# A change to a kernel

A Trainium2 kernel in Tile. Each change is traced through the code before it is run; then its result is given, and at the end why.

## The inputs

From the reference program:

~~~python
kernel_name = 'mk_decoder_postln_d1_seqx_r4_3c0ffb'
~~~

The reference program's inputs, by name, type and shape:

~~~text
x: float32 [16, 512, 256]
ctx_512: float32 [16, 64, 128]
L0_attn_pre_norm_w: float32 [256]
L0_attn_in_proj_w: float32 [768, 256]
L0_attn_short_w: float32 [768, 1, 3]
L0_attn_short_b: float32 [768]
L0_attn_log_poles: float32 [256, 16, 1]
L0_attn_residues: float32 [256, 16]
L0_attn_D_skip: float32 [256]
L0_attn_out_proj_w: float32 [256, 256]
L0_attn_post_norm_w: float32 [256]
L0_attn_l1_w: float32 [672, 256]
L0_attn_l2_w: float32 [672, 256]
L0_attn_l3_w: float32 [256, 672]
L0_xattn_Wk: float32 [256, 256]
L0_xattn_bk: float32 [256]
L0_xattn_Wq: float32 [256, 256]
L0_xattn_bq: float32 [256]
L0_xattn_Wv: float32 [256, 256]
L0_xattn_bv: float32 [256]
L0_xattn_Wck: float32 [128, 256]
L0_xattn_bck: float32 [256]
L0_xattn_Wcq: float32 [256, 256]
L0_xattn_bcq: float32 [256]
L0_xattn_Wcv: float32 [128, 256]
L0_xattn_bcv: float32 [256]
L0_xattn_Wp: float32 [256, 256]
L0_xattn_bp: float32 [256]
L0_ffn_U1: float32 [256, 64]
L0_ffn_V1: float32 [64, 1024]
L0_ffn_b1: float32 [1024]
L0_ffn_U2: float32 [1024, 64]
L0_ffn_V2: float32 [64, 256]
L0_ffn_b2: float32 [256]
~~~

## The kernel

This version passes the check below. Parts that the changes do not touch are left out, as marked.

~~~python
from contextlib import ExitStack
import concourse.bass as bass
import concourse.tile as tile
from concourse import mybir
from concourse._compat import with_exitstack
from concourse.masks import make_identity
F32 = mybir.dt.float32
I32 = mybir.dt.int32
AF = mybir.ActivationFunctionType
ALU = mybir.AluOpType
AX = mybir.AxisListType
PSUM = bass.MemoryType.PSUM
DRAM = bass.MemoryType.DRAM
P = 128
NEG = -1.0e30
HEADS = 16
HD = 16
SLOT = 32
VS = 17
VA = HEADS * VS + SLOT - VS + 1
HOLD = 1
FULL = (P, P)
SLOT_OF = (1, 0, 2, 3)
class Buf:
    def __init__(self, cls):
        self.cls, self.seen, self.left, self.slot, self.t = cls, [], 0, None, None
class View(Buf):
    def __init__(self, cls, shape):
        self.shape, self.tile_ = shape, None
        super().__init__(cls)
    @property
    def t(self):
        return self.shape(self.tile_)
    @t.setter
    def t(self, tile_):
        self.tile_ = tile_
class Op:
    def __init__(self, n, engines, cost, lat, prio, fn):
        self.n, self.engines, self.cost, self.lat, self.prio, self.fn = n, engines, cost, lat, prio, fn
        self.deps, self.users, self.bufs = set(), [], []
        self.ready, self.start, self.end, self.engine = 0.0, None, None, None
        self.tiling, self.urgent = FULL, False
# ... lines 43 to 50 stand in the diff
        o.tiling, o.urgent = tiling, urgent
        self.ops.append(o)
        o.deps.update(after)
        o.bufs.extend(holds)
        for items, writes in ((r, False), (w, True)):
            for item in items:
                b, part = item if isinstance(item, tuple) else (item, None)
                for p2, o2, w2 in b.seen:
                    if (writes or w2) and o2 is not o and (part is None or p2 is None or part == p2):
                        o.deps.add(o2)
                b.seen.append((part, o, writes))
# ... lines 62 to 68 stand in the diff
        if o.urgent or o.tiling == FULL:
            return 0
        return self.HOLD if tiling == FULL else -self.STAY / 2
    def schedule(self):
        import heapq
        for o in self.ops:
            for d in o.deps:
                d.users.append(o)
            for b in o.bufs:
                b.left += 1
        waits = {o: len(o.deps) for o in self.ops}
        free = {c: [(0.0, n) for n in range(len(ts))] for c, ts in self.tiles.items()}
# ... lines 81 to 83 left out
        tiling = FULL
# ... lines 85 to 97 left out
        while left:
# ... lines 99 to 102 left out
            for e in self.ENGINES:
# ... lines 104 to 106 left out
                while cand[e]:
# ... lines 108 to 112 left out
                    if chosen is not None and o.prio - self.STAY >= rank:
                        break
                    if o.ready <= now and startable(o, now):
                        rank_ = o.prio + (self.change(o, tiling) if e == "PE" else 0)
                        if chosen is None or rank_ < rank:
                            chosen, rank = o, rank_
                        if e != "PE":
# ... lines 120 to 127 left out
                if e == "PE" and o.tiling != tiling:
                    o.empty = self.EMPTY[tiling[1]]
                    tiling = o.tiling
# ... lines 131 to 133 left out
                o.end = until[e] + o.lat
# ... lines 135 to 147 left out
                for u in o.users:
                    waits[u] -= 1
                    u.ready = max(u.ready, o.end if u.engines == [e] and not o.lat else o.end + self.CROSS)
# ... lines 151 to 153 left out
    def emit(self):
        for o in self.schedule():
            for b in o.bufs:
                b.t = self.tiles[b.cls][b.slot[1]]
            o.fn(o.engine)
@with_exitstack
def decoder_layer(
    ctx: ExitStack,
    tc: tile.TileContext,
    x: bass.AP,
    cross: bass.AP,
    pre_w: bass.AP,
    in_wT: bass.AP,
    conv_w: bass.AP,
    conv_b: bass.AP,
    poles: bass.AP,
    resid: bass.AP,
    skip: bass.AP,
    out_wT: bass.AP,
    post_w: bass.AP,
    l1T: bass.AP,
    l2T: bass.AP,
    l3T: bass.AP,
    wq: bass.AP,
    bq: bass.AP,
    wk: bass.AP,
    bk: bass.AP,
    wv: bass.AP,
    bv: bass.AP,
    wcq: bass.AP,
    bcq: bass.AP,
    wck: bass.AP,
    bck: bass.AP,
    wcv: bass.AP,
    bcv: bass.AP,
    wp: bass.AP,
    bp: bass.AP,
    u1: bass.AP,
    v1: bass.AP,
    b1: bass.AP,
    u2: bass.AP,
    v2: bass.AP,
    b2: bass.AP,
    out: bass.AP,
):
    nc = tc.nc
    B, T, D = x.shape
    TC, CC = cross.shape[1:]
    KD = D // P
    NT = T // P
    NZ = 3 * KD
    NS = poles.shape[2]
# ... lines 206 to 208 left out
    RANK, DFF = v1.shape
    NH = DFF // P
    G = HEADS * SLOT // P
    HPG = HEADS // G
    assert T == 512 and D == 256 and TC == 64 and CC == P and B <= 32 and FE == P // NT
    const = ctx.enter_context(tc.tile_pool(name="const", bufs=1))
    dram = ctx.enter_context(tc.tile_pool(name="dram", bufs=1, space=DRAM))
    ident = const.tile([P, P], F32, name="ident")
    make_identity(nc, ident)
    mask_qk = const.tile([P, P], F32, name="mask_qk")
    nc.gpsimd.memset(mask_qk, 0.0)
    nc.gpsimd.affine_select(
        out=mask_qk, in_=mask_qk, compare_op=ALU.is_ge, fill=NEG, base=0,
        pattern=[[-1, P]], channel_multiplier=1,
# ... lines 223 to 230 stand in the diff
        return [home.tile(shape, F32, name=f"{name}{k}") for k in range(n)]
    def pe(n):
        return 0.005 + 0.00167 * n
    def tiled(n):
        return 0.005 + 0.00167 * n
    def dve(n):
        return 0.16 + n / 960.0
    def act(n, bias=False):
        return 0.18 + n / 1200.0 + (0.12 if bias else 0.0)
    def pool_(n):
        return 0.2 + n / 470.0
    TR = 0.44
    ROWS4, ROWS2, COLS4, COLS2, BOTH = (SLOT, P), (P // 2, P), (P, SLOT), (P, P // 2), (P // 2, SLOT)
    def copy(e, dst, src):
        if e == "DVE":
            nc.vector.tensor_copy(dst, src)
        else:
            nc.scalar.copy(dst, src)
    def rsqrt_op(small, col, scl, eps, prio, cs=slice(0, NT)):
        def fn(e):
            st = small.t[:, cs, :]
            nc.gpsimd.tensor_scalar(st[:, :, 8:9], st[:, :, col : col + 1], scl, eps, ALU.mult, ALU.add)
            nc.gpsimd.tensor_tensor(st[:, :, 8:9], st[:, :, 8:9], mhalf[:, cs].unsqueeze(2), ALU.pow)
        plan.op("POOL", 1.4, fn, prio, r=[small], w=[(small, "r")])
    def rms_ops(x, prio):
        sq, junk = Buf("small"), Buf("junk")
        for c in range(NT):
            plan.op(
                "ACT", act(D) + 0.2,
                lambda e, c=c: nc.scalar.activation(
                    junk.t, x.t[:, c, :], AF.Square, accum_out=sq.t[:, c, 0:1]
                ),
                prio, r=[(x, c)], w=[(sq, c), junk],
# ... lines 264 to 277 stand in the diff
            ps = Buf("mm")
            def tr(e, k=k, ps=ps):
                for c in range(NT):
                    nc.tensor.transpose(ps.t[:, bass.ts(c, P)], view(src.t)[:, c, bass.ts(k, P)], ident)
            plan.op("PE", TR, tr, prio, r=[src], w=[ps])
            plan.op(
                "ACT DVE", (act(T), dve(T)), lambda e, k=k, ps=ps: copy(e, dst.t[:, k, :], ps.t), prio,
                r=[ps], w=[(dst, k)],
            )
        return dst
    R8 = 8
    NR = D // HPG
    with ExitStack() as front:
        fp_ = front.enter_context(tc.tile_pool(name="front", bufs=1))
# ... lines 292 to 304 stand in the diff
        inw = fp_.tile([P, KD, 3 * D], F32, name="inw")
        prew = fp_.tile([P, KD], F32, name="prew")
        cw = fp_.tile([P, NZ, 3], F32, name="cw")
        cb = fp_.tile([P, NZ], F32, name="cb")
        xv = fp_.tile([P, D, NT * B], F32, name="xv")
        lprow = dram.tile([D, NS], F32, name="lprow")
        near = fp_.tile([P, (D + 1) * NS], F32, name="near")
        nc.gpsimd.memset(near[:, D * NS :], 0.0)
# ... lines 313 to 334 stand in the diff
        XV, HPAD, NEAR, INW, CW, LP, W = (Buf("none") for _ in range(7))
        pool["none"] = [None] * 7
        marks = []
        def at_seq(b):
            return marks[b : b + 1] if b >= 0 else ()
        def load_in(dst, src, prio, w, after=()):
            plan.op("SP", 0.4, lambda e: nc.sync.dma_start(out=dst, in_=src), prio, w=w, lat=4.0, after=after)
        def project(b):
            pr = b * 100
            x_ = View("x", lambda t: t.rearrange("p (c d) -> p c d", c=NT))
            plan.op(
                "SP", 0.4,
                lambda e: nc.sync.dma_start(out=x_.t, in_=x[b].rearrange("(c p) d -> p c d", p=P)), pr - 1000,
                w=[x_], lat=4.0, after=at_seq(b - 3),
            )
            if b == 0:
                load_in(prew, pre_w, -900, [(INW, "p")])
                for k in range(KD):
                    load_in(inw[:, k, :], in_wT[bass.ts(k, P), :], -900, [(INW, k)])
                load_in(cw, conv_w, -890, [(CW, 0)])
                load_in(cb, conv_b, -890, [(CW, 1)])
                for k in range(KD):
                    plan.op(
                        "DVE", 0.9,
                        lambda e, k=k: nc.vector.tensor_scalar(
                            inw[:, k, :], inw[:, k, :], prew[:, k : k + 1], None, ALU.mult
                        ),
# ... lines 362 to 368 stand in the diff
            for m in (2, 4, 3, 5, 0, 1):
                ps, t = Buf("mm"), Buf("row")
                def mm(e, m=m, ps=ps):
                    for k in range(KD):
# ... lines 373 to 379 stand in the diff
                        t.t, ps.t, AF.Identity, bias=cb[:, m : m + 1], scale=cw[:, m, 2:3]
                    ),
                    pr + 10, r=[ps, CW], w=[t],
                )
                for lag in (1, 2):
                    plan.op(
                        "DVE", dve(T) + 0.05,
                        lambda e, m=m, lag=lag, ps=ps, t=t: nc.vector.scalar_tensor_tensor(
                            t.t[:, lag:], ps.t[:, 0 : T - lag], cw[:, m, 2 - lag : 3 - lag], t.t[:, lag:],
                            ALU.mult, ALU.add,
                        ),
                        pr + 10, r=[ps], w=[t],
                    )
                zs[m] = t
                if m < KD:
                    plan.op(
                        "SP", 0.4,
                        lambda e, m=m, t=t: nc.sync.dma_start(out=gates[b][:, bass.ts(m, T)], in_=t.t), pr,
                        r=[t], lat=3.0,
                    )
            for k in range(KD):
                plan.op(
                    "POOL", 1.3,
                    lambda e, a=zs[KD + k], c=zs[2 * KD + k]: nc.gpsimd.tensor_tensor(a.t, a.t, c.t, ALU.mult),
                    pr, r=[zs[2 * KD + k]], w=[zs[KD + k]],
                )
            for k in range(KD):
# ... lines 407 to 410 left out
                plan.op("PE", TR, tr, pr, r=[zs[KD + k]], w=[ps])
                plan.op(
                    "ACT DVE", (1.04, 1.04),
                    lambda e, k=k, ps=ps: copy(
                        e, xv[:, bass.ts(k, P), b :: B].rearrange("p d j -> p j d"),
                        ps.t.rearrange("p (j d) -> p j d", j=NT),
                    ),
                    pr, r=[ps], w=[(XV, (b, k))],
                )
        for b in range(B):
            project(b)
        for k, (dst, src) in enumerate(((lp, poles), (rs, resid))):
            load_in(dst[:, :, 0:NS], src, 100 + k, [(LP, k)], at_seq(0))
        load_in(sk, skip, 102, [(LP, 2)], at_seq(0))
        load_in(lprow.rearrange("(k p) n -> p k n", p=P), poles, 110, [(NEAR, "row")], at_seq(1))
        plan.op(
            "SP", 0.4,
            lambda e: nc.sync.dma_start(
                out=near[:, 0 : D * NS],
                in_=lprow.rearrange("d n -> (d n)").unsqueeze(0).to_broadcast([P, D * NS]),
            ),
            110, r=[(NEAR, "row")], w=[(NEAR, n) for n in range(8)], lat=9.0,
        )
        ps = Buf("mm")
        def turn_poles(e, ps=ps):
            for n, src in enumerate((lp, rs)):
                for c in range(HPG):
                    cols = ident.rearrange("p (q c r) -> p q c r", c=HPG, r=R8)[:, :, c, :]
                    for k in range(KD):
                        nc.tensor.matmul(
                            ps.t[bass.ts(c, SLOT), bass.ts(n * KD + k, NR // KD)], src[:, k, :], cols,
                            start=True, stop=True,
                        )
        plan.op("PE", 1.5, turn_poles, 170, r=[LP], w=[ps])
        for n, t in enumerate((lpT, rsT)):
            plan.op(
                "DVE", 0.25, lambda e, n=n, t=t, ps=ps: nc.vector.tensor_copy(t, ps.t[:, bass.ts(n, NR)]), 170,
                r=[ps], w=[(LP, f"T{n}")],
            )
        for k in range(KD):
            h = Buf("h")
            for n in range(NS):
                ee = Buf("e")
                plan.op(
                    "ACT", 0.36,
                    lambda e, k=k, n=n, ee=ee: nc.scalar.activation(
                        ee.t, steps, AF.Exp, scale=lp[:, k, n : n + 1]
                    ),
                    160, r=[(LP, 0)], w=[ee],
# ... lines 460 to 472 stand in the diff
                r=[h], w=[(HPAD, k)], lat=3.0,
            )
        plan.op(
            "SP", 0.4, lambda e: nc.sync.dma_start(out=hpad[D : D + 1, :], in_=zero_row), 160, w=[(HPAD, KD)],
            lat=3.0,
        )
        for n in range(8):
            plan.op(
                "ACT", 0.75,
                lambda e, n=n: nc.scalar.activation(
                    near[:, bass.ts(n, T)], near[:, bass.ts(n, T)], AF.Exp, scale=back
# ... lines 484 to 587 stand in the diff
                for par in range(2):
# ... lines 589 to 598 stand in the diff
        parts_ = [0]
        def fetch(dst, src):
            parts_[0] += 1
            n = parts_[0]
            load_in(dst, src, 450, [(W, n)], at_seq(min(2 + n // 4, B - 2)))
        def load(src, shape, name):
            t = weights.tile(shape, F32, name=name)
            fetch(t, src)
            return t
        def rows(src, name):
            return load(src.rearrange("(k p) f -> p k f", p=P), [P, src.shape[0] // P, src.shape[1]], name)
        def heads_in(src, kk, dst):
            flat = Buf("row")
            parts_[0] += 1
            n = parts_[0]
            plan.op(
                "SP", 0.4, lambda e: nc.sync.dma_start(out=flat.t, in_=src[bass.ts(kk, P), :]), 450, w=[flat],
                lat=4.0, after=at_seq(2 + n // 4),
            )
            plan.op(
                "POOL", 0.8,
                lambda e: nc.gpsimd.tensor_copy(
                    dst, flat.t.rearrange("p (h s) -> p h s", s=SLOT)[:, :, 1 : 1 + HD]
# ... lines 622 to 624 left out
        def slotted(parts, k, name):
            t = weights.tile([P, k, HEADS, SLOT], F32, name=name)
            if len(parts) == 1:
                nc.gpsimd.memset(t, 0.0)
            for src, at in parts:
                for kk in range(k):
                    heads_in(src, kk, t[:, kk, :, at : at + HD])
            return t.rearrange("p k h s -> p k (h s)")
        def slotted_bias(parts, name):
            t = weights.tile([P, G], F32, name=name)
            nc.gpsimd.memset(t, 0.0)
            for src, at in parts:
                for r in range(HPG):
                    rows_at = r * SLOT + at
                    fetch(t[rows_at : rows_at + HD, :], src[r * SLOT + 1 : r * SLOT + 1 + HD, :])
# ... lines 640 to 648 left out
        for n in range(2):
            for r in range(HPG):
                at = n * HPG * HD + r * HD
                fetch(bk_s[at : at + HD, :], bk[r * SLOT + 1 : r * SLOT + 1 + HD, n::2])
# ... lines 653 to 660 left out
        for k in range(KD):
            for wt in (w_l1, w_l2):
                plan.op(
                    "POOL", 2.0,
                    lambda e, k=k, wt=wt: nc.gpsimd.tensor_scalar(
                        wt[:, k, :], wt[:, k, :], postw[:, k : k + 1], None, ALU.mult
# ... lines 667 to 673 left out
        for n in range(2):
            half = bass.ts(n, RANK)
# ... lines 676 to 683 left out
        for par in range(2):
# ... lines 685 to 694 left out
        for n, src in enumerate((bv, bcv)):
# ... lines 696 to 702 left out
        bvb, ps = Buf("row"), Buf("mm")
        plan.op(
            "DVE", 0.4,
            lambda e: nc.vector.tensor_copy(
                bvb.t[:, 0 : KD * P].rearrange("p (k n) -> p k n", k=KD),
                bvt[:, 0, :].unsqueeze(2).to_broadcast([P, KD, P]),
# ... lines 709 to 716 left out
        plan.op("PE", 0.9, bias_mm, 900, r=[W, bvb], w=[ps])
        plan.op(
            "DVE", 0.4, lambda e: nc.vector.tensor_tensor(bias_p, ps.t[:, 0:D], bias_p, ALU.add), 900, r=[ps, W]
        )
        ctxT = weights.tile([CC, B * TC], F32, name="ctxT")
        cflat = cross.rearrange("b k c -> (b k) c")
        for n in range(B * TC // P):
            ct, ps_ = Buf("row"), Buf("mm")
            plan.op(
                "SP", 0.4, lambda e, n=n, ct=ct: nc.sync.dma_start(out=ct.t[:, 0:CC], in_=cflat[bass.ts(n, P), :]),
                900, w=[ct], lat=3.0, after=at_seq(4 + n),
            )
            plan.op(
                "PE", 0.15, lambda e, ct=ct, ps_=ps_: nc.tensor.transpose(ps_.t[:, 0:CC], ct.t[:, 0:CC], ident),
                900, r=[ct], w=[ps_],
            )
            plan.op(
                "ACT DVE", (0.3, 0.3), lambda e, n=n, ps_=ps_: copy(e, ctxT[:, bass.ts(n, P)], ps_.t[:, 0:CC]), 900,
# ... lines 735 to 739 left out
    psum = ctx.enter_context(tc.tile_pool(name="ps", bufs=1, space=PSUM, reuse_waits="tile"))
    scale = 1.0 / float(HD) ** 0.5
    pool = {
        "scores": tiles(psum, "scores", 1, [P, HPG, T]),
        "av": tiles(psum, "av", 1, [P, T]),
        "mm": tiles(psum, "mm", 3, [P, T]),
        "xt": tiles(kept, "xt", 5, [P, NT, D]),
        "yt": tiles(kept, "yt", 1, [P, KD, T]),
        "gate": tiles(kept, "gate", 1, [P, KD * T]),
        "y1": tiles(kept, "y1", 1, [P, NT, D]),
        "xT": tiles(kept, "xT", 3, [P, KD, T]),
        "gT": tiles(kept, "gT", 1, [P, NF, T]),
        "gE": tiles(kept, "gE", 1, [P, P]),
        "row": tiles(kept, "row", 6, [P, T]),
        "q": tiles(kept, "q", 11, [P, T]),
        "keys": tiles(kept, "keys", 5, [P, TC + T]),
        "kcs": tiles(kept, "kcs", 2, [P, 2, G, TC]),
        "ctx2": tiles(kept, "ctx2", 2, [CC, 2, TC]),
        "va": tiles(kept, "va", 2, [P, NT, VA]),
        "vc": tiles(kept, "vc", 2, [P, HEADS // 2, SLOT]),
        "maxes": tiles(kept, "maxes", 2, [P, NT, HPG, SLOT]),
        "ex": tiles(kept, "ex", 3, [P, HPG * T]),
        "nd": tiles(kept, "nd", 3, [P, 2, T]),
        "sums": tiles(kept, "sums", 2, [P // 2, P]),
        "dn": tiles(dram, "dn", 2, [2 * HPG, SLOT, 2, T]),
        "di": tiles(dram, "di", 2, [2 * HPG, 2, T]),
        "dk": tiles(dram, "dk", 2, [2 * HPG, SLOT, T]),
        "junk": tiles(kept, "junk", 1, [P, D]),
        "small": tiles(kept, "small", 8, [P, NT, 10]),
    }
    for t in pool["va"]:
        nc.gpsimd.memset(t, 0.0)
        nc.gpsimd.memset(t[:, :, 0 : HEADS * VS : VS], 1.0)
    for t in pool["vc"]:
        nc.gpsimd.memset(t, 0.0)
        nc.gpsimd.memset(t[:, :, 0:1], 1.0)
    for par in range(2):
        fixed = pool["row"][par]
        nc.gpsimd.memset(fixed, 0.0)
        nc.vector.tensor_scalar(fixed, fixed, first_rows[par], None, ALU.add)
        for t in pool["dk"]:
# ... lines 781 to 787 stand in the diff
    gelus_pe = [[] for _ in range(B + 3)]
    exps_pe = [[] for _ in range(B + 3)]
    def layernorm_ops(x, prio, at_once=NT):
        for c0 in range(0, NT, at_once):
            small, cs = Buf("small"), slice(c0, c0 + at_once)
            for c in range(c0, c0 + at_once):
                def stats(e, c=c, small=small):
                    nc.vector.bn_stats(small.t[:, c, 0:6], x.t[:, c, :])
                    nc.vector.bn_aggr(small.t[:, c, 6:8], small.t[:, c, 0:6])
                plan.op("DVE", 0.6, stats, prio, r=[(x, c)], w=[(small, c)])
            rsqrt_op(small, 7, 1.0, 1e-5, prio, cs)
            def shift(e, small=small, cs=cs):
                st = small.t[:, cs, :]
                nc.gpsimd.tensor_scalar(st[:, :, 9:10], st[:, :, 6:7], -1.0, None, ALU.mult)
                nc.gpsimd.tensor_tensor(st[:, :, 9:10], st[:, :, 9:10], st[:, :, 8:9], ALU.mult)
            plan.op("POOL", 0.5, shift, prio, w=[small])
            for c in range(c0, c0 + at_once):
                def norm(e, c=c, small=small):
                    st = small.t
                    nc.scalar.activation(
                        x.t[:, c, :], x.t[:, c, :], AF.Identity, bias=st[:, c, 9:10], scale=st[:, c, 8:9]
                    )
                plan.op("ACT", act(D, True) + 0.05, norm, prio, r=[small], w=[(x, c)])
    def to_tokens(xT, w, res, prio):
        for cp in range(NT // 2):
            ps = Buf("mm")
            for cc in range(2):
                for k in range(KD):
                    def mm(e, cp=cp, cc=cc, k=k, ps=ps):
                        nc.tensor.matmul(
                            ps.t[:, bass.ts(cc, D)], xT.t[:, k, bass.ts(2 * cp + cc, P)], w[:, k, :],
                            start=(k == 0), stop=(k == KD - 1),
                        )
                    plan.op("PE", pe(D), mm, prio, r=[xT], w=[ps])
            add_op(ps, res, res, cp, prio)
    def add_op(ps, src, dst, cp, prio):
        def fn(e):
            sl = slice(2 * cp, 2 * cp + 2)
            nc.vector.tensor_tensor(
                dst.t[:, sl, :], ps.t.rearrange("p (c d) -> p c d", c=2), src.t[:, sl, :], ALU.add
            )
        w = [(dst, 2 * cp), (dst, 2 * cp + 1)]
        plan.op("DVE", dve(T), fn, prio, r=[ps] + ([] if src is dst else [src]), w=w)
    def add_row(x, row, prio):
        def fn(e):
            nc.gpsimd.tensor_tensor(x.t, x.t, row.unsqueeze(1).to_broadcast([P, NT, D]), ALU.add)
        plan.op("POOL", pool_(NT * D), fn, prio, w=[x])
    def first_block(b, after):
# ... lines 836 to 851 stand in the diff
            plan.op(
                "POOL", pool_(T),
                lambda e, k=k: nc.gpsimd.tensor_tensor(
                    yt.t[:, k, :], yt.t[:, k, :], gate.t[:, bass.ts(k, T)], ALU.mult
                ),
                p0 - 100, r=[gate], w=[(yt, k)],
            )
        y1 = Buf("y1")
        for cp in range(NT // 2):
            ps = Buf("mm")
            for cc in range(2):
                for k in range(KD):
                    def outp(e, cp=cp, cc=cc, k=k, ps=ps):
                        nc.tensor.matmul(
                            ps.t[:, bass.ts(cc, D)], yt.t[:, k, bass.ts(2 * cp + cc, P)], outw[:, k, :],
                            start=(k == 0), stop=(k == KD - 1),
                        )
                    plan.op("PE", pe(D), outp, p0, r=[(yt, k)], w=[ps], after=after)
            add_op(ps, x_, y1, cp, p0)
        sq = rms_ops(y1, p0)
        for cp in range(NT // 2):
            sl = slice(2 * cp, 2 * cp + 2)
            plan.op(
                "POOL", pool_(T),
                lambda e, sl=sl: nc.gpsimd.tensor_tensor(x_.t[:, sl, :], x_.t[:, sl, :], y1.t[:, sl, :], ALU.add),
                p0, r=[(y1, 2 * cp), (y1, 2 * cp + 1)], w=[(x_, 2 * cp), (x_, 2 * cp + 1)],
            )
        scale_ops(y1, sq, p0, "ACT")
        zT = transposed(y1, lambda t: t, p0)
        gT = Buf("gT")
        for f in range(NF):
            halves = []
            for w in (w_l1, w_l2):
                ps = Buf("mm")
                for k in range(KD):
# ... lines 887 to 890 left out
                    gelus_pe[b].append(plan.op("PE", pe(T), mm, p1 - k, r=[(zT, k)], w=[ps]))
                    if f == HOLD:
# ... lines 893 to 895 left out
            ge = Buf("row")
# ... lines 897 to 901 left out
            plan.op(
                "DVE", dve(T),
                lambda e, f=f, pb=pb, ge=ge: nc.vector.tensor_tensor(
                    gT.t[:, f, :], pb.t, ge.t, ALU.mult
# ... lines 906 to 908 left out
        ps, ge, gE = Buf("mm"), Buf("row"), Buf("gE")
        def mm_e(e, ps=ps):
# ... lines 911 to 917 left out
        gelus_pe[b].append(plan.op("PE", 0.88, mm_e, p1, r=[zT], w=[ps], tiling=COLS4))
# ... lines 919 to 923 left out
        plan.op(
            "DVE", dve(P),
            lambda e, ps=ps, ge=ge: nc.vector.tensor_tensor(gE.t, ps.t[:, P : 2 * P], ge.t[:, 0:P], ALU.mult), p1,
            r=[ps, ge], w=[gE],
        )
        for cp in range(NT // 2):
# ... lines 930 to 943 left out
    def attention(b, x_):
        p0, p1, p3 = (b - 1) * 1000 + 600, b * 1000, (b + 1) * 1000 + 250
        xT = transposed(x_, lambda t: t, p0)
# ... lines 947 to 970 left out
        if b % 2 == 0:
# ... lines 972 to 980 left out
            plan.op(
# ... lines 982 to 986 left out
                p0, r=[ps], w=[kcs_of[-1]],
            )
        kcs = kcs_of[-1]
        twice, ps = Buf("ctx2"), Buf("mm")
# ... lines 991 to 1004 left out
        for half in range(2):
            part = bass.ts(half, TC)
            plan.op(
                "ACT DVE", (act(P), dve(P)),
                lambda e, half=half, part=part, ps=ps: copy(
# ... lines 1010 to 1026 left out
        def quotients(src, dst, written, heads, prio):
            ysb, ps, rd = Buf("row"), Buf("mm"), Buf("small")
            plan.op("ACT DVE", (act(T), dve(T)), lambda e: copy(e, ysb.t, src.t), prio, r=[src], w=[ysb])
            def turn(e):
# ... lines 1031 to 1069 left out
        def maxima(g):
            if g % 2 == 0:
                mxs[g] = mxs[g + 1] = Buf("maxes")
            q, kk, mx, par = qs[g], keys[g], mxs[g], g % 2
            ps_ = p1+10*g-50
            for use in (((1, TC), (0, TC)), ((2, TC), (3, None)), ((3, 0),)):
# ... lines 1076 to 1083 left out
                def mm(e, use=use, sc=sc):
                    at = 0
# ... lines 1086 to 1095 left out
                def mx_op(e, use=use, sc=sc):
# ... lines 1097 to 1103 left out
                    else:
                        at = (TC if i == 2 else 0) + i * P
# ... lines 1106 to 1121 left out
        def shifted(g):
# ... lines 1123 to 1127 left out
            for gg in range(g, g + 2):
                q = qs[gg]
                qas[gg], cqas[gg] = Buf("q"), Buf("q")
                for row, dst in ((self_rows[gg % 2], qas[gg]), (cross_rows[gg % 2], cqas[gg])):
                    plan.op(
                        "DVE", dve(T) + 0.05,
                        lambda e, row=row, dst=dst, q=q: nc.vector.scalar_tensor_tensor(
# ... lines 1135 to 1138 left out
        def sums(g0):
# ... lines 1140 to 1147 left out
            for uses in fills:
                sc, ex = Buf("scores"), Buf("ex")
                kqs = {g: (keys[g], qas[g]) for g, _ in uses}
                def mm(e, uses=uses, sc=sc):
                    at = 0
# ... lines 1153 to 1161 left out
                    "PE", sum(tiled(T - j * P) for _, j in uses), mm, p1 + 13,
# ... lines 1163 to 1171 left out
                at = 0
                for g, j in uses:
                    n = T - j * P
                    plan.op(
                        "POOL", 0.65,
                        lambda e, ex=ex, at=at: nc.gpsimd.affine_select(
                            out=ex.t.rearrange("p (r n) -> p r n", r=HPG)[:, :, at : at + P],
                            in_=ex.t.rearrange("p (r n) -> p r n", r=HPG)[:, :, at : at + P],
                            compare_op=ALU.is_ge, fill=0.0, base=0,
                            pattern=[[0, HPG], [1, P]], channel_multiplier=-1,
# ... lines 1182 to 1213 left out
                "PE", tiled(T) + 0.05, cm, p1 + 13, r=[kcs, cqas[g], cqas[g + 1]], w=[sc], tiling=(SLOT, P // 2),
# ... lines 1215 to 1223 left out
        def cross_sums(g):
            ex, pb_ = exc[g], p1 + 10 * g + 30
            cavs = [Buf("mm"), Buf("mm")]
            def cwm(e):
                for r in range(HPG):
                    for half in range(2):
                        part = bass.ts(half, TC)
# ... lines 1231 to 1234 left out
            plan.op("PE", tiled(T) + 0.05, cwm, pb_ - 6, r=[vc, ex], w=cavs, tiling=BOTH)
# ... lines 1236 to 1326 left out
    def ffn(b, x_):
        last = b == B - 1
        window, before = B + 1 if last else min(b + 3, B), len(x_.seen)
# ... lines 1330 to 1334 left out
        ps, pT = Buf("mm"), Buf("row")
# ... lines 1336 to 1341 left out
        for fp in range(NH // 2):
            hp = [Buf("mm"), Buf("mm")]
            def hm(e, fp=fp, hp=hp):
                for s in range(2):
                    half = bass.ts(s, RANK)
                    nc.tensor.matmul(hp[s].t, v1_s[half, bass.ts(fp, P)], pT.t[half, :], start=True, stop=True)
            gelus_pe[window].append(plan.op("PE", tiled(T), hm, p3, r=[pT], w=hp, tiling=ROWS2))
# ... lines 1349 to 1364 left out
            plan.op("PE", tiled(T), qm, p3 - 1, r=hT, w=[acc], tiling=COLS2)
        qT = Buf("row")
        plan.op("ACT DVE", (act(T), dve(T)), lambda e: copy(e, qT.t, acc.t), p3, r=[acc], w=[qT])
        for cp in range(NT // 2):
# ... lines 1369 to 1388 left out
    for b in range(B):
        x_ = first_block(b, begun)
# ... lines 1391 to 1416 left out
def kernel(**inputs):
# ... lines 1418 to 1421 left out
    at = {k[len("L0_attn_"):]: v for k, v in a.items() if k.startswith("L0_attn_")}
# ... lines 1423 to 1476 left out
~~~

## The check

Each version is built for the chip and then run in the instruction-level simulator with its race detector on. The run must end, and the outputs must be finite and agree with the reference within bounds. A version can fail by a data race, a semaphore race, a deadlock, NaN or inf, wrong values, a read of memory that it has not written, or a refusal by the build. The simulator fills memory that was never written with NaN and refuses most reads of bytes that still belong to an earlier tile. Tile gives a tile its slot at its first write; tiles of one tag take their slots in the order in which the code first writes them, while other ready work may be reordered; a deadlock over slots is found when the kernel is built.

## Change 1, to the kernel above

~~~diff
--- before.py
+++ after.py
@@ -43,8 +43,9 @@
 class Plan:
     ENGINES = ("PE", "DVE", "ACT", "POOL", "SP")
     CROSS = 0.18
-    def __init__(self, tiles):
+    def __init__(self, tiles, hold=0, stay=0):
         self.tiles, self.ops = tiles, []
+        self.HOLD, self.STAY = hold, stay
     EMPTY = {P: 0.215, P // 2: 0.16, P // 4: 0.145}
     def op(self, engines, cost, fn, prio, r=(), w=(), lat=0.0, after=(), tiling=FULL, urgent=False, holds=()):
         o = Op(len(self.ops), engines.split(), cost, lat, prio, fn)
@@ -62,7 +63,6 @@
                 if b not in o.bufs:
                     o.bufs.append(b)
         return o
-    HOLD, STAY = 1000, 1000
     def change(self, o, tiling):
         if o.tiling == tiling:
             return -self.STAY if tiling != FULL else 0
@@ -223,8 +223,9 @@
     )
     mhalf = const.tile([P, NT], F32, name="mhalf")
     nc.gpsimd.memset(mhalf, -0.5)
-    hpad = dram.tile([D + 1, P], F32, name="hpad")
-    yconv = dram.tile([NT, B, D, P], F32, name="yconv")
+    HB = P // 2
+    hpad = dram.tile([D + 1, HB], F32, name="hpad")
+    yconv = dram.tile([2, NT, B, D, HB], F32, name="yconv")
     gates = dram.tile([B, P, KD * T], F32, name="gates")
     weights = ctx.enter_context(tc.tile_pool(name="weights", bufs=1))
     def tiles(home, name, n, shape):
@@ -264,14 +265,14 @@
             )
         rsqrt_op(sq, 0, 1.0 / D, 1e-6, prio)
         return sq
-    def scale_ops(x, sq, prio, on="DVE"):
+    def scale_ops(x, sq, prio, on):
         for c in range(NT):
             def fn(e, c=c):
-                if e == "DVE":
-                    nc.vector.tensor_scalar(x.t[:, c, :], x.t[:, c, :], sq.t[:, c, 8:9], None, ALU.mult)
+                if e == "POOL":
+                    nc.gpsimd.tensor_scalar(x.t[:, c, :], x.t[:, c, :], sq.t[:, c, 8:9], None, ALU.mult)
                 else:
                     nc.scalar.activation(x.t[:, c, :], x.t[:, c, :], AF.Copy, scale=sq.t[:, c, 8:9])
-            plan.op(on, 0.4 if on == "DVE" else act(D, True), fn, prio, r=[sq], w=[(x, c)])
+            plan.op(on, pool_(D) if on == "POOL" else act(D, True), fn, prio, r=[sq], w=[(x, c)])
     def transposed(src, view, prio, dst=None):
         dst = dst or Buf("xT")
         for k in range(KD):
@@ -292,13 +293,14 @@
         fps = front.enter_context(tc.tile_pool(name="psf", bufs=1, space=PSUM))
         pool = {
             "mm": tiles(fps, "fmm", 8, [P, T]),
-            "x": tiles(fp_, "fx", 11, [P, R8 * P]),
-            "row": tiles(fp_, "frow", 9, [P, T]),
-            "state": tiles(fp_, "state", 2, [P, R8, HPG * B]),
+            "x": tiles(fp_, "fx", 10, [P, R8 * P]),
+            "row": tiles(fp_, "frow", 8, [P, T]),
+            "state": tiles(fp_, "state", 2, [P, R8, 2 * NT * B]),
+            "far": tiles(fp_, "far", 2, [P, R8, HB]),
             "small": tiles(fp_, "fsmall", 4, [P, NT, 10]),
             "junk": tiles(fp_, "fjunk", 1, [P, D]),
-            "h": tiles(fp_, "h", 1, [P, P]),
-            "e": tiles(fp_, "e", 2, [P, P]),
+            "h": tiles(fp_, "h", 1, [P, HB]),
+            "e": tiles(fp_, "e", 2, [P, HB]),
             "tmp": tiles(fp_, "tmp", 1, [P, R8, B]),
         }
         plan = Plan(pool)
@@ -313,22 +315,33 @@
         lp = fp_.tile([P, KD, SLOT], F32, name="lp")
         rs = fp_.tile([P, KD, SLOT], F32, name="rs")
         sk = fp_.tile([P, KD], F32, name="sk")
-        zero_row = fp_.tile([1, P], F32, name="zero_row")
+        zero_row = fp_.tile([1, HB], F32, name="zero_row")
         nc.gpsimd.memset(zero_row, 0.0)
         nc.gpsimd.memset(lp, 0.0)
         nc.gpsimd.memset(rs, 0.0)
         lpT = fp_.tile([P, NR], F32, name="lpT")
         rsT = fp_.tile([P, NR], F32, name="rsT")
         aT = fp_.tile([P, NR], F32, name="aT")
-        ramp_i = fp_.tile([P, P], I32, name="ramp_i")
-        steps = fp_.tile([P, P], F32, name="steps")
-        ramp = fp_.tile([P, P], F32, name="ramp")
+        ramp_i = fp_.tile([P, HB], I32, name="ramp_i")
+        steps = fp_.tile([P, HB], F32, name="steps")
+        ramp = fp_.tile([P, HB], F32, name="ramp")
+        tri = fp_.tile([P, HB], F32, name="tri")
+        nc.gpsimd.memset(tri, 1.0)
+        for n in range(2):
+            half = bass.ts(n, HB)
+            nc.gpsimd.affine_select(
+                out=tri[half, :], in_=tri[half, :], compare_op=ALU.is_ge, fill=0.0, base=HB - 1,
+                pattern=[[-1, HB]], channel_multiplier=-1,
+            )
         back = fp_.tile([P, 1], F32, name="back")
-        nc.gpsimd.iota(ramp_i, pattern=[[-1, P]], base=P - 1, channel_multiplier=0)
+        nc.gpsimd.iota(ramp_i, pattern=[[-1, HB]], base=HB - 1, channel_multiplier=0)
         nc.vector.tensor_copy(steps, ramp_i)
         nc.vector.tensor_scalar(ramp, steps, 1.0, None, ALU.add)
         back_i = fp_.tile([P, 1], I32, name="back_i")
-        nc.gpsimd.iota(back_i, pattern=[[0, 1]], base=P - 1, channel_multiplier=-1)
+        for n in range(2):
+            nc.gpsimd.iota(
+                back_i[bass.ts(n, HB), :], pattern=[[0, 1]], base=HB - 1, channel_multiplier=-1
+            )
         nc.vector.tensor_copy(back, back_i)
         for t in pool["state"]:
             nc.gpsimd.memset(t[:, :, 0:B], 0.0)
@@ -362,7 +375,7 @@
                         -900, r=[(INW, "p")], w=[(INW, k)],
                     )
             sq = rms_ops(x_, pr - 120)
-            scale_ops(x_, sq, pr - 120)
+            scale_ops(x_, sq, pr - 120, "POOL")
             xT = transposed(x_, lambda t: t, pr - 120, View("x", lambda t: t.rearrange("p (k n) -> p k n", k=KD)))
             marks.append(plan.ops[-1])
             zs = {}
@@ -373,7 +386,7 @@
                         nc.tensor.matmul(
                             ps.t, inw[:, k, bass.ts(m, P)], xT.t[:, k, :], start=(k == 0), stop=(k == KD - 1)
                         )
-                plan.op("PE", KD * pe(T), mm, pr + 10, r=[xT, INW], w=[ps])
+                plan.op("PE", KD * pe(T), mm, pr + 10, r=[xT, INW], w=[ps], holds=[t])
                 plan.op(
                     "ACT", act(T, True),
                     lambda e, m=m, ps=ps, t=t: nc.scalar.activation(
@@ -460,13 +473,13 @@
                 )
                 def add(e, k=k, n=n, ee=ee, h=h):
                     if n == 0:
-                        nc.vector.tensor_scalar(h.t[:, 0:P], ee.t, rs[:, k, n : n + 1], None, ALU.mult)
+                        nc.vector.tensor_scalar(h.t, ee.t, rs[:, k, n : n + 1], None, ALU.mult)
                     else:
                         nc.vector.scalar_tensor_tensor(
-                            h.t[:, 0:P], ee.t, rs[:, k, n : n + 1], h.t[:, 0:P], ALU.mult, ALU.add
+                            h.t, ee.t, rs[:, k, n : n + 1], h.t, ALU.mult, ALU.add
                         )
                     if n == NS - 1:
-                        nc.vector.tensor_tensor(h.t[:, P - 1 : P], h.t[:, P - 1 : P], sk[:, k : k + 1], ALU.add)
+                        nc.vector.tensor_tensor(h.t[:, HB - 1 : HB], h.t[:, HB - 1 : HB], sk[:, k : k + 1], ALU.add)
                 plan.op("DVE", 0.32, add, 160, r=[ee, (LP, 1), (LP, 2)], w=[h])
             plan.op(
                 "SP", 0.4, lambda e, k=k, h=h: nc.sync.dma_start(out=hpad[bass.ts(k, P), :], in_=h.t), 160,
@@ -484,104 +497,110 @@
                 ),
                 170, w=[(NEAR, n)],
             )
-        plan.op("ACT", 0.4, lambda e: nc.scalar.activation(aT, lpT, AF.Exp, scale=float(P)), 170, r=[(LP, "T0")], w=[(NEAR, "a")])
+        plan.op("ACT", 0.4, lambda e: nc.scalar.activation(aT, lpT, AF.Exp, scale=float(HB)), 170, r=[(LP, "T0")], w=[(NEAR, "a")])
         for blk in range(NR // R8):
             pc = 5000 + blk * 100
             d0 = blk * R8 * HPG
             toes = []
-            for c in range(HPG):
-                toe = View("x", lambda t: t.rearrange("p (d u) -> p d u", u=P))
-                def load_toe(e, toe=toe, at=d0 + c * R8):
-                    hp = hpad[at : at + R8, :]
-                    src = bass.AP(hp.tensor, hp.offset, [[1, P], [1, R8 * P]])
-                    nc.sync.dma_start(out=toe.t.rearrange("p d u -> p (d u)"), in_=src)
-                early = blk * HPG + c < 5
+            for cp in range(HPG // 2):
+                toe = View("x", lambda t: t.rearrange("p (d u) -> p d u", u=HB))
+                def load_toe(e, toe=toe, at=d0 + cp * 2 * R8):
+                    hp = hpad[at : at + 2 * R8, :]
+                    for n in range(2):
+                        src = bass.AP(hp.tensor, hp.offset, [[1, HB], [1, 2 * R8 * HB]])
+                        nc.sync.dma_start(out=toe.t[bass.ts(n, HB)].rearrange("p d u -> p (d u)"), in_=src)
+                early = blk * HPG // 2 + cp < 5
                 plan.op(
-                    "SP", 0.4, load_toe, pc - 50, r=[HPAD], w=[toe], lat=4.0,
-                    after=at_seq(4 + c if early else B - 1),
+                    "SP", 1.0, load_toe, pc - 50, r=[HPAD], w=[toe], lat=4.0,
+                    after=at_seq(4 + 2 * (blk * HPG // 2 + cp) if early else B - 1),
                 )
                 plan.op(
-                    "POOL", 1.35,
-                    lambda e, toe=toe: nc.gpsimd.affine_select(
-                        out=toe.t, in_=toe.t, compare_op=ALU.is_ge, fill=0.0, base=P - 1,
-                        pattern=[[0, R8], [-1, P]], channel_multiplier=-1,
+                    "POOL", pool_(2 * R8 * HB),
+                    lambda e, toe=toe: nc.gpsimd.tensor_tensor(
+                        toe.t, toe.t, tri.unsqueeze(1).to_broadcast([P, 2 * R8, HB]), ALU.mult
                     ),
                     pc - 50, w=[toe],
                 )
                 toes.append(toe)
-            ps, st = Buf("mm"), Buf("state")
-            far = View("x", lambda t: t.rearrange("p (r u) -> p r u", u=P))
+            pss, st = [Buf("mm"), Buf("mm")], Buf("state")
+            far = Buf("far")
             for rr in range(0, R8, 2):
-                def near_mm(e, rr=rr, ps=ps, d0=d0):
+                def near_mm(e, rr=rr, pss=pss, d0=d0):
                     for r in range(rr, rr + 2):
                         for c in range(HPG):
                             d = d0 + c * R8 + r
-                            nc.tensor.matmul(
-                                ps.t[bass.ts(c, SLOT), bass.ts(r, (NT - 1) * B)],
-                                near[:, d * NS : d * NS + SLOT], xv[:, d, 0 : (NT - 1) * B],
-                                start=True, stop=True,
-                            )
-                plan.op("PE", 0.25, near_mm, pc, r=[XV, NEAR], w=[ps], tiling=COLS4)
-            def evac_state(e, ps=ps, st=st, blk=blk):
-                n = (NT - 1) * B
-                nc.vector.tensor_tensor(
-                    st.t[:, :, B:], ps.t[:, 0 : R8 * n].rearrange("p (r n) -> p r n", n=n),
-                    rsT[:, bass.ts(blk, R8)].unsqueeze(2).to_broadcast([P, R8, n]), ALU.mult,
-                )
-            plan.op("DVE", 0.6, evac_state, pc, r=[ps, (LP, "T1")], w=[st])
-            for j in range(2, NT):
+                            for n in range(2):
+                                half = bass.ts(n, HB)
+                                nc.tensor.matmul(
+                                    pss[n].t[bass.ts(c, SLOT), bass.ts(r, NT * B)],
+                                    near[half, d * NS : d * NS + SLOT], xv[half, d, :], start=True, stop=True,
+                                )
+                plan.op("PE", 0.45, near_mm, pc, r=[XV, NEAR], w=pss, tiling=BOTH, holds=[st])
+            for n in range(2):
+                def evac_state(e, n=n, ps=pss[n], st=st, blk=blk):
+                    cols = (NT - n) * B
+                    at = NT * B if n == 0 else B
+                    nc.vector.tensor_tensor(
+                        st.t[:, :, at : at + cols], ps.t.rearrange("p (r n) -> p r n", r=R8)[:, :, 0:cols],
+                        rsT[:, bass.ts(blk, R8)].unsqueeze(2).to_broadcast([P, R8, cols]), ALU.mult,
+                    )
+                plan.op("DVE", 0.7, evac_state, pc, r=[pss[n], (LP, "T1")], w=[(st, n)])
+            for j in range(2, 2 * NT):
+                before, at = ((j - 1) % 2 * NT + (j - 1) // 2) * B, (j % 2 * NT + j // 2) * B
+                def step(e, before=before, at=at, st=st, blk=blk, tmp=None):
+                    eng = nc.vector if e == "DVE" else nc.gpsimd
+                    eng.tensor_tensor(
+                        tmp.t, st.t[:, :, before : before + B],
+                        aT[:, bass.ts(blk, R8)].unsqueeze(2).to_broadcast([P, R8, B]), ALU.mult,
+                    )
+                    eng.tensor_tensor(st.t[:, :, at : at + B], st.t[:, :, at : at + B], tmp.t, ALU.add)
                 tmp = Buf("tmp")
                 plan.op(
-                    "POOL", 0.5,
-                    lambda e, j=j, tmp=tmp, st=st, blk=blk: nc.gpsimd.tensor_tensor(
-                        tmp.t, st.t[:, :, bass.ts(j - 1, B)],
-                        aT[:, bass.ts(blk, R8)].unsqueeze(2).to_broadcast([P, R8, B]), ALU.mult,
-                    ),
-                    pc, r=[st, (NEAR, "a")], w=[tmp],
-                )
-                plan.op(
-                    "POOL", 0.5,
-                    lambda e, j=j, tmp=tmp, st=st: nc.gpsimd.tensor_tensor(
-                        st.t[:, :, bass.ts(j, B)], st.t[:, :, bass.ts(j, B)], tmp.t, ALU.add
-                    ),
-                    pc, r=[tmp], w=[st],
+                    "DVE POOL", (0.6, 1.0), lambda e, step=step, tmp=tmp: step(e, tmp=tmp), pc,
+                    r=[(NEAR, "a")], w=[st, tmp],
                 )
             for r in range(R8):
                 plan.op(
-                    "ACT", 0.36,
+                    "ACT", 0.3,
                     lambda e, r=r, far=far, blk=blk: nc.scalar.activation(
                         far.t[:, r, :], ramp, AF.Exp, scale=lpT[:, blk * R8 + r : blk * R8 + r + 1]
                     ),
                     pc, r=[(LP, "T0")], w=[(far, r)],
                 )
             ys = [Buf("mm") for _ in range(HPG)]
-            for c in range(HPG):
-                def toe_mm(e, c=c, ys=ys, toe=toes[c], d0=d0):
+            for turn in range(2):
+                def toe_mm(e, turn=turn, ys=ys, toes=toes, d0=d0):
+                    for c in range(HPG // 2):
+                        for rp in range(R8 // 2):
+                            for n in range(2):
+                                cc = c + (turn + n) % 2 * 2
+                                half = bass.ts(n, HB)
+                                for par in range(2):
+                                    r = par * R8 // 2 + rp
+                                    nc.tensor.matmul(
+                                        ys[cc].t[bass.ts(par, 64), n * 256 + rp * HB : n * 256 + (rp + 1) * HB],
+                                        xv[half, d0 + cc * R8 + r, :], toes[cc // 2].t[half, cc % 2 * R8 + r, :],
+                                        start=(rp == 0 and turn == 0), stop=False, skip_group_check=True,
+                                    )
+                def far_mm(e, n=turn, ys=ys, st=st, far=far):
                     for rp in range(R8 // 2):
                         for par in range(2):
                             r = par * R8 // 2 + rp
-                            nc.tensor.matmul(
-                                ys[c].t[bass.ts(par, 64), bass.ts(rp, P)], xv[:, d0 + c * R8 + r, :],
-                                toe.t[:, r, :], start=(rp == 0), stop=False, skip_group_check=True,
-                            )
-                plan.op("PE", 0.9, toe_mm, pc + 10, r=[XV, toes[c]], w=[ys[c]], tiling=COLS2)
-            for par in range(2):
-                def far_mm(e, par=par, ys=ys, st=st, far=far):
-                    for rp in range(R8 // 2):
-                        r = par * R8 // 2 + rp
-                        for c in range(HPG):
-                            part = slice(c * SLOT, c * SLOT + NS)
-                            nc.tensor.matmul(
-                                ys[c].t[bass.ts(par, 64), bass.ts(rp, P)], st.t[part, r, :], far.t[part, r, :],
-                                start=False, stop=True, skip_group_check=True,
-                            )
-                plan.op("PE", 0.65, far_mm, pc + 10, r=[st, far], w=ys, tiling=(SLOT, P // 2))
+                            for c in range(HPG):
+                                part = slice(c * SLOT, c * SLOT + NS)
+                                nc.tensor.matmul(
+                                    ys[c].t[bass.ts(par, 64), n * 256 + rp * HB : n * 256 + (rp + 1) * HB],
+                                    st.t[part, r, bass.ts(n, NT * B)], far.t[part, r, :],
+                                    start=False, stop=True, skip_group_check=True,
+                                )
+                plan.op("PE", 1.2, toe_mm, pc + 10, r=[XV] + toes, w=ys, tiling=(HB, HB))
+                plan.op("PE", 0.95, far_mm, pc + 10, r=[st, far], w=ys, tiling=(SLOT, P // 2))
             for c in range(HPG):
-                o = View("row", lambda t: t.rearrange("p (q u) -> p q u", u=P))
+                o = View("row", lambda t: t.rearrange("p (q u) -> p q u", u=HB))
                 plan.op(
                     "ACT DVE", (act(T), dve(T)),
                     lambda e, c=c, o=o, ys=ys: copy(
-                        e, o.t, ys[c].t.rearrange("p (q u) -> p q u", u=P)[:, :, ::-1]
+                        e, o.t, ys[c].t.rearrange("p (q u) -> p q u", u=HB)[:, :, ::-1]
                     ),
                     pc + 10, r=[ys[c]], w=[o],
                 )
@@ -589,10 +608,10 @@
                     plan.op(
                         "ACT", 0.1,
                         lambda e, c=c, o=o, par=par, d0=d0: nc.scalar.dma_start(
-                            out=yconv.rearrange("j b d t -> (j b) d t")[
-                                :, d0 + c * R8 + par * R8 // 2 : d0 + c * R8 + (par + 1) * R8 // 2, :
+                            out=yconv.rearrange("n j b d t -> (j b) n d t")[
+                                :, :, d0 + c * R8 + par * R8 // 2 : d0 + c * R8 + (par + 1) * R8 // 2, :
                             ],
-                            in_=o.t[bass.ts(par, 64)],
+                            in_=o.t[bass.ts(par, 64)].rearrange("p (n q) u -> p n q u", n=2),
                         ),
                         pc + 10, r=[o], lat=3.0,
                     )
@@ -781,7 +800,7 @@
             nc.sync.dma_start(out=t[bass.ts(par, HPG), HD:, :], in_=fixed[0 : HPG * HD, :])
     for t in pool["maxes"]:
         nc.gpsimd.memset(t, 0.0)
-    plan = Plan(pool)
+    plan = Plan(pool, 1000, 1000)
     mlp_pe = [[] for _ in range(B + 3)]
     gelus = [[] for _ in range(B + 3)]
     exps = [[] for _ in range(B + 3)]
@@ -836,16 +855,17 @@
         p0, p1, p2 = (b - 2) * 1000 + 300, (b - 1) * 1000 + 100, (b - 1) * 1000 + 150
         yt, gate, x_ = Buf("yt"), Buf("gate"), Buf("xt")
         def load_y(e, k):
-            nc.sync.dma_start(
-                out=yt.t[:, k, :].rearrange("p (j t) -> p j t", j=NT),
-                in_=yconv[:, b, bass.ts(k, P), :].rearrange("j p t -> p j t"),
-            )
+            for n in range(2):
+                nc.sync.dma_start(
+                    out=yt.t[:, k, :].rearrange("p (j n t) -> p j n t", n=2, t=HB)[:, :, n],
+                    in_=yconv[n, :, b, bass.ts(k, P), :].rearrange("j p t -> p j t"),
+                )
         def load_g(e):
             nc.sync.dma_start(out=gate.t, in_=gates[b])
         def load_x(e):
             nc.sync.dma_start(out=x_.t, in_=x[b].rearrange("(c p) d -> p c d", p=P))
         for k in range(KD):
-            plan.op("SP", 0.1, lambda e, k=k: load_y(e, k), p0 - 500, w=[(yt, k)], lat=4.0)
+            plan.op("SP", 1.0, lambda e, k=k: load_y(e, k), p0 - 500, w=[(yt, k)], lat=4.0)
         plan.op("SP", 0.1, load_g, p0 - 500, w=[gate], lat=4.0)
         plan.op("SP", 0.1, load_x, p0 - 500, w=[x_], lat=4.0)
         for k in range(KD):
~~~

### Trace

1. Inventory, in diff order.
 - `Plan`: `HOLD`/`STAY` become arguments. The front plan gets 0, 0 and the main plan 1000, 1000.
 - `hpad` is [257, 64]; `yconv` is [2, NT, B, D, 64].
 - `scale_ops`: DVE becomes POOL, and `on` loses its default.
 - Tags: x 11→10, row 9→8, `state` doubled, new `far` (2 slots), `h` and `e` halved.
 - Constants: new `tri`; `steps`, `ramp`, `back` now count 64 positions.
 - The projection mm holds its row tile.
 - The filter `h` has 64 taps; `aT` uses 64.
 - Block loop: toes cover 16 channels in two partition halves; near matmuls go to two banks; state steps run 2..7; toe/far matmuls run in two turns.
 - `o`, the yconv store and `load_y` are re-laid out.

2. Sizes. `near[:, bass.ts(n, T)]` for 8 n covers D*NS = 4096, so NS = 16. The output slice of 64 rows matches NT*B, so B = 16. NR = 64, giving 8 blocks.

3. Plan constants. `change` reads `self.HOLD` and `self.STAY`, now set in `__init__` before use. With 0, 0 it returns zeros. The printed loop's `o.prio - self.STAY >= rank` still ends. The module-level `HOLD` is a separate name.

4. `scale_ops`. The two printed calls pass "POOL" and "ACT". `nc.gpsimd.tensor_scalar` with a per-partition SBUF scalar already stands in the `postw` op; x and sq are in SBUF, so no PSUM operand reaches GpSimd.

5. Constants. `steps[u]` = 63-u, `ramp` = 64-u. `back` is 63 down to 0 in each half, provided that `iota` counts channels from the slice's first partition. The Trainium skill does not say; an operand's start address plus active channel count points that way. `tri` keeps 63-u-p ≥ 0 under the same reading, in each half.

6. Filter and toes. `h[d,u]` is lag 63-u, with the skip added at column 63. Toe element (p, d, u) reads `hpad` flat at*64+p+64d+u. For p+u ≤ 63 that is lag 63-p-u, which is the lag from position p to time 63-u; the output is reversed by `::-1`. For p+u > 63 it is the next row, finite, times 0. The last toe has at = 240; its maximum offset is 63+1023 = 1086, row 256 column 62, inside the `zero_row` row. NaN through the product? `hpad` is fully written and the load has `r=[HPAD]`, so that closes.

7. Toe tile: [P, 1024] = 16×64. Both halves are loaded, each [64, 1024]. The consumer uses `toes[cc // 2].t[half, cc % 2 * R8 + r, :]`: cc = 3, r = 7 is index 15 of toe 1, channel d0+31, as loaded from d0+16. Early toes: 2*blk+cp < 5, marks 4, 6, 8, 10, 12, all below 16.

8. Near matmuls. lhsT is [64, 32], rhs [64, 64], output rows 32c, columns 64r; r = 7 ends at 512, one bank. Row tile n=0 writes only `pss[0]`, n=1 only `pss[1]`, so no bank takes two row tiles. Each is a complete group. The final slice ends at 255*16+32 = 4112 = 257*16, the zeroed tail included.

9. State. Subblock i = 2j+n; its entry state sits at (i%2*4 + i//2)*16. The near product of (j, n=0) must enter i = 2j+1, columns 64+16j: evac n=0 writes 64..127. (j, n=1) enters 2j+2, columns 16(j+1): evac n=1 writes 16..63 from 48 columns. Columns 0..15 stay at the memset zero. Steps: j=2 takes 64→16, j=3 takes 16→80, j=7 takes 48→112. That is the right chain with `aT` = exp(64·lp). `step`'s `tmp` default is overridden by the lambda, and all its operands are in SBUF for either engine. Far exponent 64-u at time t = 63-u is t+1, agreeing with near's 63-p.

10. Accumulation in `ys`. Turn 0: n=0 writes banks 0, 1 and n=1 writes 2, 3; turn 1 swaps them. Start is at rp=0 in turn 0, once per bank and par, so it clears both quadrants of that par before anything else of this block. Suspicion: does far n=0, before turn 1, hit unwritten columns of banks 2, 3? Yes: columns 0..255 there have clear bits, so the far product overwrites, sets the bits, and turn 1's n=0 toe product adds. Far n=1 finds columns 256..511 written in all four banks and adds. No later start clears anything. The four ops stay in order through `w=ys`. All 512 columns and 128 rows are written.

11. Row tiles in one bank. Inside a toe turn each bank has one row tile; inside far each bank c has row tile c. Between ops, far c=2 (rows 64-95) into bank 2 is followed by turn 1, n=0 (rows 0-63) into bank 2. Could they overlap? The skill's TensorE and PSUM pages state that matmuls start and complete in program order, and the collision between row tiles was measured within one tiling mode. Here the mode changes (32,64)→(64,64), and `EMPTY` charges the array's emptying at each such change. This does not look like a collision, but it is the tightest point.

12. Slots in the plan. State has 2, and near holds `st`, so at most two blocks own `pss`: 4 banks plus 4 `ys` = 8. Row: 8 covers a batch's 6. x: 5 early toes, 3 loaded inputs (`at_seq(b - 3)`) and 2 transposes = 10, and the transposes drain through the projections. `tmp` is freed by each step. These tiles are separately named, so Tile itself has no slot rotation among them.

13. Output. `o` has q = 4n+rp, matching column n*256+rp*64. The store maps (j b) rows, n, four channels, 64 times; j and b merge since they are adjacent dims. `load_y` places n at j*128+n*64+t. Every `yconv` element is written: 8 blocks × 4 c × 2 par × 4 = 256 channels.

14. Space per partition: x -4096, row -2048, state +4096, far +4096, h -256, e -512, ramps and zero row -1024, tri +256: net +512 bytes. The total cannot be formed because the weights are partly left out; the growth is small.

15. Weighing. No certain fault appears. Remaining risks are the 512 bytes, slice-relative iota, and the row-tile handover of step 11. The riskiest new access is the far product written before its toe product; `start=(rp == 0 and turn == 0)` closes it, having cleared the whole bank earlier. A pass is expected.

Verdict before the run: it passes the check (chance of passing: 80 in 100).

### Result

The version failed with a data race.

~~~text
PsumBankConflict: PSUM bank conflict (core 0): PE WRITE(fmm2_86) and the earlier PE WRITE(fmm2_86) both use PSUM bank 2, partitions 0-31, and nothing orders them: the earlier instruction is PE instruction #1801 and engine PE is only synchronized with PE instructions through #1786. PSUM collision: two Tensor Engine matmuls from different row tiles (stationary operands at SBUF partitions 64 and 0, tiling mode 64x64) write the same PSUM bank quadrant (partitions 0-63 and 0-63) without ordering. The PE array runs different row tiles of one tiling mode concurrently; on trn2 this is NRT error 1004 (PSUM_COLLISION) at 4 or more fp32 columns per matmul and silently wrong sums at 1-2 columns.
Prior Instruction I-3051 :  PE Matmult out=[dt.float32@fmm2_86_set+448:[[512, 64], [1, 64]]] in=[dt.float32@fx7_99_set+65728:[[1024, 64], [1, 64]], dt.float32@xv_127_set+1064128:[[16384, 64], [1, 64]]] start_tensor_calc=False stop_tensor_calc=False tile_size=(64, 64) tile_position=(64, 0) 
Current Instruction I-3223 :  PE Matmult wait:S[DMAHW1_49]>=352 out=[dt.float32@fmm2_86_set:[[512, 64], [1, 64]]] in=[dt.float32@fx7_99_set:[[1024, 64], [1, 64]], dt.float32@xv_127_set+15360:[[16384, 64], [1, 64]]] start_tensor_calc=False stop_tensor_calc=False tile_size=(64, 64) tile_position=(0, 0) 
~~~

## Trying a fix

Both writes go to `fmm2`, a `ys` bank. The earlier one, tile_position (64, 0), starts at column 448 = 256 + 3*64 and takes `xv` channel 243: `blk` 7, `cc` 2, `n` 1, so `turn` 0. The current one, (0, 0), column 0, channel 240, is `cc` 2, `n` 0, `turn` 1. Step 11 weighed far against toe, whose modes differ; it missed toe against toe, both 64x64. The far matmuls between them bring no wait covering #1801. The new index `c + (turn + n) % 2 * 2` sends both row tiles into each bank. Far needs one bank per `c`, so splitting by `n` as well would take eight `ys` banks per block. A repair must make PE wait: evacuating each finished half before `turn` 1 supplies that within four.

~~~diff
--- before.py
+++ after.py
@@ -569,4 +569,5 @@
                 )
             ys = [Buf("mm") for _ in range(HPG)]
+            outs = [View("row", lambda t: t.rearrange("p (q u) -> p q u", u=HB)) for _ in range(HPG)]
             for turn in range(2):
                 def toe_mm(e, turn=turn, ys=ys, toes=toes, d0=d0):
@@ -579,9 +580,9 @@
                                     r = par * R8 // 2 + rp
                                     nc.tensor.matmul(
-                                        ys[cc].t[bass.ts(par, 64), n * 256 + rp * HB : n * 256 + (rp + 1) * HB],
+                                        ys[cc].t[bass.ts(par, 64), bass.ts(rp, HB)],
                                         xv[half, d0 + cc * R8 + r, :], toes[cc // 2].t[half, cc % 2 * R8 + r, :],
-                                        start=(rp == 0 and turn == 0), stop=False, skip_group_check=True,
+                                        start=(rp == 0), stop=False, skip_group_check=True,
                                     )
-                def far_mm(e, n=turn, ys=ys, st=st, far=far):
+                def far_mm(e, turn=turn, ys=ys, st=st, far=far):
                     for rp in range(R8 // 2):
                         for par in range(2):
@@ -590,19 +591,22 @@
                                 part = slice(c * SLOT, c * SLOT + NS)
                                 nc.tensor.matmul(
-                                    ys[c].t[bass.ts(par, 64), n * 256 + rp * HB : n * 256 + (rp + 1) * HB],
-                                    st.t[part, r, bass.ts(n, NT * B)], far.t[part, r, :],
+                                    ys[c].t[bass.ts(par, 64), bass.ts(rp, HB)],
+                                    st.t[part, r, bass.ts((c // 2 + turn) % 2, NT * B)], far.t[part, r, :],
                                     start=False, stop=True, skip_group_check=True,
                                 )
                 plan.op("PE", 1.2, toe_mm, pc + 10, r=[XV] + toes, w=ys, tiling=(HB, HB))
                 plan.op("PE", 0.95, far_mm, pc + 10, r=[st, far], w=ys, tiling=(SLOT, P // 2))
+                for c in range(HPG):
+                    n = (c // 2 + turn) % 2
+                    plan.op(
+                        "ACT DVE", (act(T // 2), dve(T // 2)),
+                        lambda e, c=c, n=n, outs=outs, ys=ys: copy(
+                            e, outs[c].t[:, bass.ts(n, R8 // 2), :],
+                            ys[c].t[:, 0 : T // 2].rearrange("p (q u) -> p q u", u=HB)[:, :, ::-1],
+                        ),
+                        pc + 10, r=[ys[c]], w=[(outs[c], n)],
+                    )
             for c in range(HPG):
-                o = View("row", lambda t: t.rearrange("p (q u) -> p q u", u=HB))
-                plan.op(
-                    "ACT DVE", (act(T), dve(T)),
-                    lambda e, c=c, o=o, ys=ys: copy(
-                        e, o.t, ys[c].t.rearrange("p (q u) -> p q u", u=HB)[:, :, ::-1]
-                    ),
-                    pc + 10, r=[ys[c]], w=[o],
-                )
+                o = outs[c]
                 for par in range(2):
                     plan.op(
~~~

Each turn now fills columns 0 to 255 of bank `c` with half `(c // 2 + turn) % 2`, toe then far, and a copy takes them out. Turn 1 overwrites those columns, so PE waits for a copy that itself waited for turn 0. `start` at `rp` 0 of each turn clears both quadrants of its `par`. Four `ys` banks remain. Four `row` tiles per block are held longer, at most eight for two blocks. A space limit or an unseen later fault remains possible. Chance of passing: 82 in 100.

The patched version passed the check.

The run confirms that the copies between the turns close the reported pair; the patched version was not run on a chip. It cures the fault, giving up overlap: turn 1 in a bank waits for its copy. "A repair must make PE wait" and "eight `ys` banks" are false under the check's rule, which goes by bank quadrant: halves by `n` on disjoint partitions would fit four banks. AWS's sentence on row tiles, though, goes by the whole bank. The changed `start` was not tested alone.

## Why change 1 failed

The rule is in the message and on the Trainium skill's PSUM page: writes by different row tiles of one tiling mode to one bank quadrant need ordering. Before the change `toe_mm` took all 128 rows under `COLS2`, and `far_mm` kept row tile `c` in its own bank. Chip harm is unclear: matmuls start and complete in program order, with 17 toe and 32 far matmuls between in the code.

The trace in hindsight. Step 11 went wrong. It found that "Inside a toe turn each bank has one row tile" and then compared only neighbouring ops: far c=2 against turn 1. It never compared turn 0 with turn 1 directly, although both run under `tiling=(HB, HB)`, the one-mode case which step 11 itself recalled as measured.

It then took program order and a cost-model table, `EMPTY`, as ordering. The Trainium skill quotes AWS that different row tiles may not access one bank at the same time and that software must synchronize them. Step 10's "stay in order through `w=ys`" is the plan's issue order, not a wait.

The pair step 11 did weigh, of two different modes, is not named by the message. The patched version still has such pairs: in turn 1, in the bank of `ys[0]`, n=1 toes on rows 64-127 and then far c=0 in the row tile at rows 0-31. The simulator accepted them, which settles nothing about the chip. Step 15 listed the row-tile handover as a risk but called the far product the riskiest access, which the result does not bear out. Steps 8 and 14 recount correctly.

To carry over. When matmuls run in row tiles, list the row tile of every write to each PSUM bank quadrant across all turns, not just within one op, and look for a wait between writes by different row tiles of one tiling mode. Do not count an intervening matmul group of another tiling mode as the ordering between two such writes.
